# A change to a kernel

A Trainium2 kernel in Tile for eight cores. Each change is traced through the code before it is run; then its result is given, and at the end why.

## The inputs

From the reference program:

~~~python
kernel_name = 'mk_vit_tower_d1_tok_img256_r4_248e32'
~~~

The reference program's inputs, by name, type and shape, before any split over the cores:

~~~text
x: bfloat16 [32, 64, 64, 64]
L0_tok_ln_q_w: bfloat16 [64]
L0_tok_ln_q_b: bfloat16 [64]
L0_tok_Wq: bfloat16 [64, 64]
L0_tok_ln_kv_w: bfloat16 [64]
L0_tok_ln_kv_b: bfloat16 [64]
L0_tok_Wkv: bfloat16 [128, 64]
L0_tok_proj_w: bfloat16 [64, 64]
L0_tok_proj_b: bfloat16 [64]
L0_attn_Wx: bfloat16 [64, 128]
L0_attn_bx: bfloat16 [128]
L0_attn_Wbc: bfloat16 [64, 256]
L0_attn_bbc: bfloat16 [256]
L0_attn_Wd: bfloat16 [64, 128]
L0_attn_bd: bfloat16 [128]
L0_attn_Wy: bfloat16 [128, 64]
L0_attn_by: bfloat16 [64]
L0_ffn_w1s: bfloat16 [255, 64]
L0_ffn_b1s: bfloat16 [255]
L0_ffn_w2s: bfloat16 [255, 64, 64]
L0_ffn_b2s: bfloat16 [255, 64]
~~~

## The kernel

This version passes the check below. Lines that stand in the diff are not repeated here, as marked.

~~~python
import contextlib
import numpy as np
import ml_dtypes
import concourse.bass as bass
from concourse import mybir
BF = mybir.dt.bfloat16
F16 = mybir.dt.float16
F32 = mybir.dt.float32
I32 = mybir.dt.int32
ALU = mybir.AluOpType
ACTF = mybir.ActivationFunctionType
AX = mybir.AxisListType
PSUM = bass.MemoryType.PSUM
EPS = 1e-5
def input_shard_spec():
    return {"x": (("core_a", "core_b", "hbm"), None, None, None)}
def _pack(c, dt):
    names, off, arrs = {}, 0, []
    for k, v in c.items():
        v = v.reshape(128, -1)
        names[k] = (off, v.shape[1])
        off += v.shape[1]
        arrs.append(v)
    return names, np.concatenate(arrs, 1).astype(dt)
def _consts():
    c = {}
    c["ident"] = np.eye(128)
    c["id16"] = np.eye(128) / 16
    c["blk64"] = np.kron(np.eye(2), np.ones((64, 64))) / 64
    st = np.zeros((128, 2, 32))
    hs = np.zeros((128, 2, 32))
    sel = np.zeros((128, 2, 128))
    for v in range(2):
        for i in range(128):
            img, h = i // 64, (i % 64) // 8
            st[i, v, 16 * v + 8 * img:16 * v + 8 * img + 8] = 1.0 / 64
            hs[i, v, 16 * v + 8 * img + h] = 1.0
# ... lines 38 to 43 stand in the diff
    need = np.zeros((128, 1))
    lev = np.zeros((128, 3, 12))
    for l in range(128):
        lev[l, 1, 7] = 1
        lev[l, 2, 8 + l % 2] = 1
        lev[l, 2, 10 + (l // 4) % 2] = 1
        n = 127 + l
        while n > 0:
            par = (n - 1) // 2
            right = n == 2 * par + 2
            wl[par, l] = 1.0 if right else -1.0
            need[l] += right
            anc[l, par] = 1.0
            n = par
    for n in range(127):
        lev[n, 0, int(np.log2(n + 1))] = 1
    ex = np.zeros((128, 6, 128))
    for k in range(6):
        ex[64 + 2 * k, k, 0:64] = 1
        ex[65 + 2 * k, k, 64:128] = 1
    c["wl"], c["anc"], c["need"], c["lev"], c["ex"] = wl, anc, need, lev, ex
    c["one"] = np.ones((128, 129))
    bf = _pack(c, ml_dtypes.bfloat16)
    ki = np.arange(128)[:, None]
    h = {}
    h["tri"] = ki < ki.T
    h["starts"] = np.concatenate([ki < 2 * np.arange(64), ki < 8 * np.arange(16), ki < 16 * np.arange(8), ki < 64 * np.arange(2)], 1)
    h["ones"] = np.ones((128, 128))
    h["pk"] = ki + 128 * np.arange(8)
    h["iota"] = np.ones((128, 1)) * np.arange(1024)
    return bf, _pack(h, np.float16)
def compute(tc, ins, kp, wp, pp):
    nc = tc.nc
    V, S, G, T = nc.vector, nc.scalar, nc.gpsimd, nc.tensor
    (names, carr), (hnames, harr) = _consts()
    cd = nc.inline_tensor(carr, name="kconsts")
    hd = nc.inline_tensor(harr, name="khalf")
    I = lambda k: ins[k]
    def psum(shape, dt=F32):
        return pp.tile(shape, dt, name="bank")
    def bank():
        return pp.tile([128, 512], F32, name="bank")
    S.preload_act_table_set("natural_log_exp_and_others")
    CT = kp.tile([128, carr.shape[1]], BF, name="CT")
    CH = kp.tile([128, harr.shape[1]], F16, name="CH")
# ... lines 89 to 137 stand in the diff
    G.memset(w1n[:], 0.0)
    nc.sync.dma_start(out=w1n[0:127, 0, :], in_=I("L0_ffn_w1s")[0:127, :])
    nc.sync.dma_start(out=w1n[:, 1, :], in_=I("L0_ffn_w1s")[127:255, :])
    b1c = kp.tile([128, 2], BF, name="b1c")
    G.memset(b1c[:], 0.0)
    b1v = I("L0_ffn_b1s")[:].rearrange("(p o) -> p o", o=1)
    nc.sync.dma_start(out=b1c[0:127, 0:1], in_=b1v[0:127, :])
    nc.sync.dma_start(out=b1c[:, 1:2], in_=b1v[127:255, :])
    LB = kp.tile([128, 3, 76], BF, name="LB")
    G.memset(LB[:], 0.0)
    nc.sync.dma_start(out=LB[0:127, 0, 12:76], in_=I("L0_ffn_b2s")[0:127, :])
    nc.sync.dma_start(out=LB[:, 1, 12:76], in_=I("L0_ffn_b2s")[127:255, :])
    W2 = kp.tile([128, 170, 64], BF, name="W2")
    w2v = I("L0_ffn_w2s").rearrange("n d o -> d n o")
    for lv, base in ((0, 0), (2, 2), (4, 10), (6, 42)):
        n0, cnt = 2 ** lv - 1, 2 ** lv
        for q in range(2):
            nc.sync.dma_start(out=W2[0:64, base + q:base + 2 * cnt:2, :], in_=w2v[:, n0:n0 + cnt, :])
        nc.sync.dma_start(out=W2[64:128, base:base + 2 * cnt, :], in_=w2v[:, n0 + cnt:n0 + 3 * cnt, :])
    def colsum(nat, row, name, scale=None):
        t = kp.tile([128, 64], F32, name=name + "_f")
        V.tensor_tensor(t[:], nat[:], row[:], ALU.mult)
        s = kp.tile([128, 1], F32, name=name + "_s")
        V.tensor_reduce(s[:], t[:], AX.X, ALU.add)
        if scale is not None:
            V.tensor_scalar(s[:], s[:], scale, None, ALU.mult)
        return t, s
    def center(nat, w, scale, name):
        t, s = colsum(nat, w, name, 1.0 / 64)
        cb = kp.tile([128, 2, 64], F16, name=name + "_c")
        V.tensor_scalar(cb[:], t[:].unsqueeze(1).to_broadcast([128, 2, 64]), s[:, 0:1], scale, ALU.subtract, ALU.mult)
        return cb
    def dup(nat, name):
        cb = kp.tile([128, 2, 64], BF, name=name)
        G.tensor_copy(cb[:], nat.unsqueeze(1).to_broadcast([128, 2, 64]))
        return cb
    def dupT(cb):
# ... lines 175 to 187 stand in the diff
    WvT = bd(kvps, 64, 64, "WvT")
    PT = bd(dupT(dup(Pw[:], "Pw2")), 0, 64, "PT")
    _, vb = colsum(Wkv, lnkb, "vb")
    vbb = kp.tile([128, 1], BF, name="vbb")
    V.tensor_copy(vbb[:], vb[:])
    PTd = kp.tile([128, 2, 64], BF, name="PTd")
    G.tensor_copy(PTd[64:128], PT[64:128, 64:128].unsqueeze(1).to_broadcast([64, 2, 64]))
    c1p = psum([128, 1])
    T.matmul(c1p[:], PTd[64:128].rearrange("p a b -> p (a b)"), vbb[64:128, :], start=True, stop=True, tile_position=(64, 0))
    c1 = kp.tile([128, 1], F32, name="c1")
# ... lines 198 to 209 stand in the diff
    V.memset(onef[:], 1.0)
    def prep3():
        V.tensor_copy(b1f[:], b1c[:])
        V.tensor_copy(need[:], C("need"))
        V.tensor_copy(pk[:], H("pk"))
# ... lines 215 to 221 stand in the diff
    bw = lambda ap: ap.rearrange("p (a w) -> p a w", a=2).unsqueeze(2).to_broadcast([128, 2, 16, 16])
    def rstd_of(mean, ex2, n, nm, dt=F32):
        m2 = wp.tile([128, n], F32, name="m2" + nm)
        S.square(m2[:], mean)
        var = m2
        V.tensor_tensor(var[:], ex2, m2[:], ALU.subtract)
        V.tensor_scalar(var[:], var[:], 0.0, EPS, ALU.max, ALU.add)
        S.activation(var[:], var[:], ACTF.Ln)
# ... lines 230 to 235 stand in the diff
        Xv = X[pr][:].rearrange("p (a s w t) -> p a s w t", a=16, s=4, w=16, t=4)
        red = psum([128, 256])
        for n in range(16):
# ... lines 239 to 252 stand in the diff
        V.tensor_scalar(q[:], qt[:], qc[:, 0:1], None, ALU.add)
        d.update(redf=redf, q=q)
# ... lines 255 to 272 stand in the diff
        d.update(rk=rk, rkb=rkb)
    def k_part(pr):
        d = st8[pr]
        lg = bank()
        for j in range(8):
# ... lines 278 to 286 stand in the diff
    def sm_part(pr):
        d = st8[pr]
        L = wp.tile([128, 512], F32, name="L")
        V.tensor_tensor(L[:], d["lg"][:], d["rk"][:], ALU.mult)
        mx = wp.tile([128, 32], F32, name="mx")
        V.tensor_reduce(mx[:].rearrange("p (a w) -> p a w", a=2), L[:].rearrange("p (a n w) -> p a w n", a=2, n=16), AX.X, ALU.max)
        L2 = L
        V.tensor_tensor(anw(L2[:]), anw(L[:]), bw(mx[:]), ALU.subtract)
        e = wp.tile([128, 512], F16, name="e")
        S.activation(e[:], L2[:], ACTF.Exp)
        sm = psum([128, 32])
        for n in range(16):
            T.matmul(sm[:], C("ident"), anw(e[:])[:, :, n, :], start=(n == 0), stop=(n == 15))
        er = wp.tile([128, 512], F16, name="er")
        V.tensor_tensor(er[:], e[:], d["rkb"][:], ALU.mult)
        rsf = wp.tile([128, 32], F32, name="rsf")
        V.reciprocal(rsf[:], sm[:])
        rs = wp.tile([128, 32], F16, name="rs")
        V.tensor_copy(rs[:], rsf[:])
        at = wp.tile([128, 512], F16, name="at")
        V.tensor_tensor(anw(at[:]), anw(er[:]), bw(rs[:]), ALU.mult)
        d["at"] = at
    def v_part(pr):
        d = st8[pr]
        av = wp.tile([128, 4096], F16, name="av")
        at = d["at"]
        for j in range(8):
            vps, aps = bank(), bank()
# ... lines 315 to 321 stand in the diff
                S.copy(as_[:], aps[:])
                V.tensor_tensor(av[:, 512 * j:512 * j + 512], vs[:], as_[:], ALU.mult)
            else:
                V.tensor_tensor(av[:, 512 * j:512 * j + 512], aps[:], vs[:], ALU.mult)
        h1p = psum([128, 256])
        avv = av[:].rearrange("p (a n w) -> p a n w", a=16, n=16)
        for n in range(16):
            T.matmul(h1p[:], PT[:], avv[:, :, n, :], start=(n == 0), stop=(n == 15))
# ... lines 330 to 349 stand in the diff
            for i in range(2):
                T.matmul(p[:, i, :], WX[:, i, k, :], xl[:], start=True, stop=True)
            P.append(p[:].rearrange("p a b -> p (a b)"))
        Pd, Pb, Px, Pc = P
        E = wp.tile([128, 512], F32, name="E")
        S.activation(E[:], Pd, ACTF.Exp, bias=bcol[:, 3:4])
        G.tensor_scalar(E[:], E[:], 1e18, None, ALU.min)
        S.activation(E[:], E[:], ACTF.Ln, bias=onef[:, 0:1])
        A = wp.tile([128, 512], F32, name="A")
        S.activation(A[:], E[:], ACTF.Exp, scale=-1.0)
        xb = wp.tile([128, 512], F32, name="xb")
        S.activation(xb[:], Px, ACTF.Identity, bias=bcol[:, 0:1])
        V.scalar_tensor_tensor(xb[:], Pb, bcol[:, 1:2], xb[:], ALU.add, ALU.mult)
        V.tensor_scalar(E[:], A[:], -1.0, 1.0, ALU.mult, ALU.add)
        V.tensor_tensor(xb[:], xb[:], E[:], ALU.mult)
        for i in range(2):
            sl = slice(256 * i, 256 * i + 256)
# ... lines 367 to 386 stand in the diff
    OH = kp.tile([128, 1024], BF, name="OH")
# ... lines 388 to 419 stand in the diff
        cp = bank()
# ... lines 421 to 426 stand in the diff
    q_part(1)
    st_part(1)
    sm_part(0)
    k_part(1)
    v_part(0)
    prep3()
    sm_part(1)
# ... lines 434 to 446 stand in the diff
    offp = psum([128, 1])
    T.matmul(offp[:], H("tri"), CS[:, 1023:1024], start=True, stop=True)
    stp = psum([1, 90])
    T.matmul(stp[:], CS[:, 1023:1024], H("starts"), start=True, stop=True)
    offm = kp.tile([128, 1], F32, name="offm")
    V.tensor_scalar(offm[:], offp[:], -1.0, None, ALU.add)
    MS = kp.tile([128, 1024], F16, name="MS")
    slp = psum([128, 8])
    slot = kp.tile([128, 8], F32, name="slot")
    Pm = kp.tile([128, 8, 1024], BF, name="Pm")
# ... lines 457 to 481 stand in the diff
        for q in range(2):
            T.matmul(xp[q][0:76, :], XG[:, t, :], Pm[:, t, half(q)], start=(t == 0), stop=(t == 7))
    sf = kp.tile([1, 90], F32, name="sf")
    V.tensor_copy(sf[:], stp[:])
    kf = kp.tile([1, 90], F32, name="kf")
    V.tensor_scalar(kf[:], sf[:], 256.0, None, ALU.is_ge)
    V.scalar_tensor_tensor(kf[:], sf[:], 512.0, kf[:], ALU.is_ge, ALU.add)
    V.scalar_tensor_tensor(kf[:], sf[:], 768.0, kf[:], ALU.is_ge, ALU.add)
    iv = kp.tile([1, 2, 96], I32, name="iv")
    G.memset(iv[:], 0)
    G.tensor_copy(iv[:, 0, 0:88], sf[:, 0:88])
    V.scalar_tensor_tensor(iv[:, 1, 0:88], kf[:, 0:88], 256.0, sf[:, 0:88], ALU.mult, ALU.add)
    le = kp.tile([1, 3, 90], F32, name="le")
    for j in range(3):
        G.tensor_scalar(le[:, j, :], sf[:], 256.0 * (j + 1), None, ALU.is_le)
    ng = kp.tile([1, 4, 3], F32, name="ng")
    for f, (a, b) in enumerate(((0, 64), (64, 80), (80, 88), (88, 90))):
        V.tensor_reduce(ng[:, f, :], le[:, :, a:b], AX.X, ALU.add)
    ig = kp.tile([1, 4, 4], I32, name="ig")
    G.memset(ig[:], 0)
    V.tensor_scalar(ig[:, 0:2, 0:3], ng[:, 0:2], -1.0, 128.0, ALU.add, ALU.mult)
    V.tensor_scalar(ig[:, 2:4, 0:3], ng[:, 2:4], -1.0, 64.0, ALU.add, ALU.mult)
    XS = kp.tile([128, 1024], F16, name="XS")
    GS = kp.tile([128, 1024], F16, name="GS")
    for q in range(2):
        S.copy(GS[64:76, half(q)], xp[q][64:76, :])
        V.tensor_copy(XS[64:128, half(q)], xp[q][0:64, :])
        S.copy(XS[0:64, half(q)], xp[q][0:64, :])
    MK = kp.tile([128, 2, 1024], F16, name="MK")
    u_ = 0
    for c in range(6):
        for q in range(2):
            gb = bank()
            T.matmul(gb[:], C("ex")[64:76, 128 * c:128 * c + 128], GS[64:76, half(q)], start=True, stop=True, tile_position=(64, 0))
            if c >= 4:
                S.copy(MK[:, c - 4, half(q)], gb[:])
            elif q == 0:
                V.tensor_tensor(Z[:, c, half(q)], gb[:], XS[:, half(q)], ALU.mult)
            else:
# ... lines 521 to 528 stand in the diff
        T.matmul(sbp[:], H("ones"), MS[:, half(q)], start=True, stop=True)
        S.copy(SB[:, half(q)], sbp[:])
    Pi = kp.tile([128, 8, 1024], BF, name="Pi")
    def inverse():
        for k in range(8):
            V.tensor_scalar(Pi[:, k, :], SB[:], pk[:, k:k + 1], None, ALU.is_equal)
    return dict(h2b=h2b, Pi=Pi, Z=Z, W2=W2, iv=iv, ig=ig, MK=MK, C=C, inverse=inverse)
def windows(tc, d, mine, wk):
    nc = tc.nc
    V, S, T = nc.vector, nc.scalar, nc.tensor
    Z, W2, iv, ig, MK, C = d["Z"], d["W2"], d["iv"], d["ig"], d["MK"], d["C"]
    why = "prefix sums of token counts, at most 1024 tokens per core; group indices are counts"
    W2f = W2[:].rearrange("p n o -> p (n o)")
    def load(ap, mx):
        return nc.values_load_multi_w_load_instructions(ap, engines=[mybir.EngineType.PE], min_val=0, max_val=mx, skip_runtime_bounds_check_because=why)[1]
    def win(R, m, w, c, g0, s, o, first, last):
        T.matmul(R[0:m].rearrange("p a b -> p (a b)")[:, bass.ds(o, 256)], w, Z[:, c, bass.ds(s, 256)], start=first, stop=last, skip_group_check=True)
    with tc.tile_pool(name="psw", bufs=1, space=PSUM) as pw:
        RA = pw.tile([128, 4, 512], F32, name="RA")
        RB = pw.tile([128, 4, 512], F32, name="RB")
        g4, g3, g1 = (load(ig[0:1, f, :], mx) for f, mx in ((1, 15 * 128), (2, 7 * 64), (3, 64)))
        s2 = load(iv[0:1, 0, 64:88], 1024)
        o2 = load(iv[0:1, 1, 64:88], 1792)
        blk = lambda j: slice(256 * (j + 1), 256 * (j + 2))
        for j in range(3):
            T.matmul(RA[0:64, j + 1, 0:256], W2f[:, bass.ds(g1[j], 64)], Z[:, 0, blk(j)], start=True, stop=False)
            T.matmul(RA[0:64, j + 1, 0:256], W2f[:, bass.ds(g3[j] + 128, 64)], Z[:, 1, blk(j)], start=False, stop=True)
        for g in range(8):
            win(RA, 64, W2[:, g // 4, :], 0, g, s2[16 + g], o2[16 + g], True, False)
            win(RA, 64, W2[:, 2 + g, :], 1, g, s2[16 + g], o2[16 + g], False, True)
        for j in range(3):
            T.matmul(RB[:, j + 1, 0:256], W2f[:, bass.ds(g4[j] + 640, 128)], Z[:, 2, blk(j)], start=True, stop=True)
        for g in range(16):
            win(RB, 128, W2[:, 10 + 2 * g:12 + 2 * g, :].rearrange("p a b -> p (a b)"), 2, g, s2[g], o2[g], True, True)
        d["inverse"]()
        Q03 = wk.tile([64, 1024], F16, name="Q03")
        Q45 = wk.tile([128, 1024], F16, name="Q45")
        Q67 = wk.tile([128, 1024], F16, name="Q67")
        f2 = lambda ap: ap.rearrange("p (a b) -> p a b", b=256)
        for q in range(2):
            S.copy(f2(Q03[:, 512 * q:512 * q + 512]), RA[0:64, 2 * q:2 * q + 2, 0:256])
        g6 = load(ig[0:1, 0, :], 63 * 128)
        for j in range(3):
            T.matmul(RA[:, j + 1, 0:256], W2f[:, bass.ds(g6[j] + 2688, 128)], Z[:, 3, blk(j)], start=True, stop=True)
        for b0, b1 in ((0, 20), (20, 40), (40, 64)):
            s6 = load(iv[0:1, 0, b0:b1], 1024)
            o6 = load(iv[0:1, 1, b0:b1], 1792)
            for k in range(b1 - b0):
                g = b0 + k
                win(RA, 128, W2[:, 42 + 2 * g:44 + 2 * g, :].rearrange("p a b -> p (a b)"), 3, g, s6[k], o6[k], True, True)
        for q in range(2):
            sl = slice(512 * q, 512 * q + 512)
            V.tensor_tensor(f2(Q45[:, sl]), RB[:, 2 * q:2 * q + 2, 0:256], f2(MK[:, 1, sl]), ALU.mult)
        for q in range(2):
            sl = slice(512 * q, 512 * q + 512)
            V.tensor_tensor(f2(Q67[:, sl]), RA[:, 2 * q:2 * q + 2, 0:256], f2(MK[:, 0, sl]), ALU.mult)
    with tc.tile_pool(name="psx", bufs=1, space=PSUM) as px:
        tp = px.tile([128, 8, 64], F32, name="tp")
        FT = wk.tile([128, 8, 64], F16, name="FT")
        for k in range(8):
            sl = slice(128 * k, 128 * k + 128)
            T.matmul(tp[:, k, :], Q03[:, sl], C("ii")[0:64, :], start=True, stop=False)
            T.matmul(tp[:, k, :], Q45[:, sl], C("ii"), start=False, stop=False)
            T.matmul(tp[:, k, :], Q67[:, sl], C("ii"), start=False, stop=True)
        S.copy(FT[:, 0:4], tp[:, 0:4])
        V.tensor_copy(FT[:, 4:8], tp[:, 4:8])
# ... lines 595 to 601 stand in the diff
    out = outs[0]
    with tc.tile_pool(name="fo", bufs=1) as fp, tc.tile_pool(name="keep", bufs=1) as kp:
        mine = fp.tile([128, 512], BF, name="mine")
        every = fp.tile([128, 8, 512], BF, name="every")
        with contextlib.ExitStack() as es:
            ps = es.enter_context(tc.tile_pool(name="ps", bufs=8, space=PSUM))
            with tc.tile_pool(name="wk", bufs=2) as wp:
                e = compute(tc, ins, kp, wp, ps)
            lt = tc.tile_pool(name="lt", bufs=1)
            lt_ = lt.__enter__()
            d = route(tc, e, lt_, lt_, ps)
        windows(tc, d, mine, lt_)
        lt.__exit__(None, None, None)
        with tc.collective(replica_groups=[list(range(8))], shared_outs=[every[:]], sems=1) as cc:
# ... lines 616 to 622 stand in the diff
~~~

## The check

Each version is built for the chip and then run in the instruction-level simulator with its race detector on. The run must end, and the outputs must be finite and agree with the reference within bounds. A version can fail by a data race, a semaphore race, a deadlock, NaN or inf, wrong values, a read of memory that it has not written, or a refusal by the build. The simulator fills memory that was never written with NaN and refuses most reads of bytes that still belong to an earlier tile. Tile gives a tile its slot at its first write; tiles of one tag take their slots in the order in which the code first writes them, while other ready work may be reordered; a deadlock over slots is found when the kernel is built.

## Change 1, to the kernel above

~~~diff
--- before.py
+++ after.py
@@ -38,6 +38,7 @@
             for q in range(4):
                 sel[32 * q + 16 * v + 8 * img + h, v, i] = 1.0
     c["st"], c["hs"], c["sel"] = st, hs, sel
+    c["cen"] = np.eye(128) - c["blk64"]
     c["ii"] = np.concatenate([np.eye(64), np.eye(64)], 0)
     wl = np.zeros((128, 128))
     anc = np.zeros((128, 128))
@@ -89,49 +90,56 @@
     C = lambda k: CT[:, names[k][0]:names[k][0] + names[k][1]]
     H = lambda k: CH[:, hnames[k][0]:hnames[k][0] + hnames[k][1]]
     nearly = names["wl"][0]
-    nc.scalar.dma_start(out=CT[:, 0:nearly], in_=cd[:, 0:nearly])
     X = [kp.tile([128, 4096], BF, name="X%d" % pr) for pr in range(2)]
-    def xload(pr):
+    def xload(pr, q):
         src = I("x")[2 * pr:2 * pr + 2].rearrange("i c h w -> (i c) (h w)")
-        for q in range(2):
-            nc.sync.dma_start(out=X[pr][:, 2048 * q:2048 * q + 2048], in_=src[:, 2048 * q:2048 * q + 2048])
-    xload(0)
-    def bcload(key, n):
+        nc.sync.dma_start(out=X[pr][:, 2048 * q:2048 * q + 2048], in_=src[:, 2048 * q:2048 * q + 2048])
+    def bcload(eng, key, n):
         t = kp.tile([128, n], BF, name="bc_" + key)
-        nc.gpsimd.dma_start(out=t[:], in_=I(key)[:].partition_broadcast(128))
+        eng.dma_start(out=t[:], in_=I(key)[:].partition_broadcast(128))
         return t
     def nat2(src, name):
         t = kp.tile([128, 64], BF, name=name)
         nc.scalar.dma_start(out=t[0:64, :], in_=src)
         nc.scalar.dma_start(out=t[64:128, :], in_=src)
         return t
-    Wq = nat2(I("L0_tok_Wq")[:, :], "Wq")
     Wkv = kp.tile([128, 64], BF, name="Wkv")
     nc.scalar.dma_start(out=Wkv[:], in_=I("L0_tok_Wkv")[:, :])
-    Pw = nat2(I("L0_tok_proj_w")[:, :], "Pw")
-    lnqw, lnqb = bcload("L0_tok_ln_q_w", 64), bcload("L0_tok_ln_q_b", 64)
-    lnkw, lnkb = bcload("L0_tok_ln_kv_w", 64), bcload("L0_tok_ln_kv_b", 64)
+    xload(0, 0)
+    Wq = nat2(I("L0_tok_Wq")[:, :], "Wq")
+    lnqw = bcload(nc.scalar, "L0_tok_ln_q_w", 64)
+    lnkw = bcload(nc.gpsimd, "L0_tok_ln_kv_w", 64)
+    lnqb = bcload(nc.gpsimd, "L0_tok_ln_q_b", 64)
+    xload(0, 1)
+    nc.scalar.dma_start(out=CT[:, 0:nearly], in_=cd[:, 0:nearly])
+    lnkb = bcload(nc.gpsimd, "L0_tok_ln_kv_b", 64)
     pbc = kp.tile([128, 1], BF, name="pbc")
     for i in range(2):
         nc.gpsimd.dma_start(out=pbc[64 * i:64 * i + 64, :], in_=I("L0_tok_proj_b")[:].rearrange("(p o) -> p o", o=1))
-    xload(1)
+    Pw = kp.tile([128, 64], BF, name="Pw")
+    for i in range(2):
+        nc.sync.dma_start(out=Pw[64 * i:64 * i + 64, :], in_=I("L0_tok_proj_w")[:, :])
     WX = kp.tile([128, 2, 4, 128], BF, name="WX")
-    G.memset(WX[:], 0.0)
+    V.memset(WX[:], 0.0)
     for i in range(2):
         sl = slice(64 * i, 64 * i + 64)
         nc.sync.dma_start(out=WX[sl, i, 0, :], in_=I("L0_attn_Wx")[:, :])
         nc.sync.dma_start(out=WX[sl, i, 1:3, :], in_=I("L0_attn_Wbc")[:, :].rearrange("c (k n) -> c k n", k=2))
         nc.sync.dma_start(out=WX[sl, i, 3, :], in_=I("L0_attn_Wd")[:, :])
+    xload(1, 0)
+    xload(1, 1)
     col = lambda k, n: I(k)[:].rearrange("(k p) -> p k", p=n)
     bcolb = kp.tile([128, 4], BF, name="bcolb")
     nc.sync.dma_start(out=bcolb[:, 0:1], in_=col("L0_attn_bx", 128))
     for k in range(2):
         nc.sync.dma_start(out=bcolb[:, 1 + k:2 + k], in_=I("L0_attn_bbc")[128 * k:128 * k + 128].rearrange("(p o) -> p o", o=1))
     nc.sync.dma_start(out=bcolb[:, 3:4], in_=col("L0_attn_bd", 128))
-    Wy = kp.tile([128, 64], BF, name="Wy")
-    nc.sync.dma_start(out=Wy[:], in_=I("L0_attn_Wy")[:, :])
-    byr = kp.tile([1, 64], BF, name="byr")
-    nc.sync.dma_start(out=byr[:], in_=I("L0_attn_by")[:].rearrange("(o n) -> o n", o=1))
+    Wy = kp.tile([128, 2, 128], BF, name="Wy")
+    V.memset(Wy[:], 0.0)
+    byc = kp.tile([128, 1], BF, name="byc")
+    for i in range(2):
+        nc.sync.dma_start(out=Wy[:, i, 64 * i:64 * i + 64], in_=I("L0_attn_Wy")[:, :])
+        nc.sync.dma_start(out=byc[64 * i:64 * i + 64, :], in_=I("L0_attn_by")[:].rearrange("(p o) -> p o", o=1))
     nc.sync.dma_start(out=CT[:, nearly:], in_=cd[:, nearly:])
     nc.sync.dma_start(out=CH[:], in_=hd[:, :])
     w1n = kp.tile([128, 2, 64], BF, name="w1n")
@@ -175,13 +183,13 @@
         ps = psum([128, 128])
         T.matmul(ps[:], cb[:].rearrange("p a b -> p (a b)"), C("ident"), start=True, stop=True)
         return ps
-    def bd(ps, c0, c1, name):
-        o = kp.tile([128, 128], F16, name=name)
+    def bd(ps, c0, c1, name, dt=F16):
+        o = kp.tile([128, 128], dt, name=name)
         G.memset(o[:], 0.0)
         V.tensor_copy(o[0:64, 0:64], ps[0:64, c0:c0 + 64])
         S.copy(o[64:128, 64:128], ps[64:128, c1:c1 + 64])
         return o
-    WqT = bd(dupT(center(Wq, lnqw, 0.125, "wq")), 0, 64, "WqT")
+    WqT = bd(dupT(center(Wq, lnqw, 0.125, "wq")), 0, 64, "WqT", F32)
     _, qc = colsum(Wq, lnqb, "qb", 0.125)
     kvps = dupT(center(Wkv, lnkw, 1.0, "wkv"))
     WkT = bd(kvps, 0, 0, "WkT")
@@ -198,12 +206,19 @@
     V.tensor_tensor(c1[:], c1p[:], pbc[:], ALU.add)
     bcol = kp.tile([128, 4], F32, name="bcol")
     V.tensor_copy(bcol[:], bcolb[:])
-    identf = kp.tile([128, 128], F32, name="identf")
+    identf, blkf, cenf = (kp.tile([128, 128], F32, name=n + "f") for n in ("ident", "blk", "cen"))
+    G.tensor_copy(cenf[:], C("cen"))
+    G.tensor_copy(blkf[:], C("blk64"))
     G.tensor_copy(identf[:], C("ident"))
+    epsc = kp.tile([128, 1], F32, name="epsc")
+    V.memset(epsc[:], EPS)
+    byf = kp.tile([128, 1], F32, name="byf")
+    V.tensor_copy(byf[:], byc[:])
     b1f = kp.tile([128, 2], F32, name="b1f")
     need = kp.tile([128, 1], F32, name="need")
     pk = kp.tile([128, 8], F32, name="pk")
-    w1T = kp.tile([128, 256], BF, name="w1T")
+    w1T = kp.tile([128, 2, 2, 128], F32, name="w1T")
+    G.memset(w1T[:], 0.0)
     Z = kp.tile([128, 4, 1280], F16, name="Z")
     ones1 = C("one")[0:1, 0:128]
     onef = kp.tile([128, 1], F32, name="onef")
@@ -215,7 +230,9 @@
         V.tensor_copy(LB[:, :, 0:12], C("lev").rearrange("p (a b) -> p a b", a=3))
         for hf in range(2):
             ps = dupT(dup(w1n[:, hf, :], "w1d%d" % hf))
-            S.copy(w1T[:, 128 * hf:128 * hf + 128], ps[:])
+            for i in range(2):
+                sl = slice(64 * i, 64 * i + 64)
+                S.copy(w1T[sl, i, hf, :], ps[sl, :])
         G.memset(Z[:, :, 1024:1280], 0.0)
     xv = lambda t, j: t[:, 512 * j:512 * j + 512].rearrange("p (q w t) -> p q t w", q=8, w=16, t=4)
     anw = lambda ap: ap.rearrange("p (a n w) -> p a n w", a=2, n=16)
@@ -230,6 +247,18 @@
         r = wp.tile([128, n], dt, name="r" + nm)
         S.activation(r[:], var[:], ACTF.Exp, scale=-0.5)
         return r, var
+    def ln_stats(src):
+        cen = psum([128, 256])
+        T.matmul(cen[:], cenf[:], src[:], start=True, stop=True)
+        sq = wp.tile([128, 256], F32, name="sqc")
+        S.square(sq[:], cen[:])
+        vr = psum([128, 256])
+        T.matmul(vr[:], blkf[:], sq[:], start=True, stop=True)
+        lv = wp.tile([128, 256], F32, name="lv")
+        S.activation(lv[:], vr[:], ACTF.Ln, bias=epsc[:, 0:1])
+        r = wp.tile([128, 256], F32, name="lr")
+        S.activation(r[:], lv[:], ACTF.Exp, scale=-0.5)
+        return cen, r
     st8 = [dict() for _ in range(2)]
     def q_part(pr):
         d = st8[pr]
@@ -239,14 +268,9 @@
             T.matmul(red[:], C("id16"), Xv[:, :, n // 4, :, n % 4], start=(n == 0), stop=(n == 15))
         redf = wp.tile([128, 256], F32, name="redf")
         S.copy(redf[:], red[:])
-        redb = wp.tile([128, 2, 256], BF, name="redb")
-        V.tensor_copy(redb[:, 0, :], redf[:])
-        S.square(redb[:, 1, :], red[:])
-        st = psum([128, 2, 256])
-        T.matmul(st[:], C("blk64"), redb[:], start=True, stop=True)
-        rq, _ = rstd_of(st[:, 0, :], st[:, 1, :], 256, "q")
+        _, rq = ln_stats(redf)
         qp = psum([128, 256])
-        T.matmul(qp[:], WqT[:], redb[:, 0, :], start=True, stop=True)
+        T.matmul(qp[:], WqT[:], redf[:], start=True, stop=True)
         qt = wp.tile([128, 256], F32, name="qt")
         V.tensor_tensor(qt[:], qp[:], rq[:], ALU.mult)
         q = wp.tile([128, 256], BF, name="q")
@@ -255,18 +279,21 @@
     def st_part(pr):
         d = st8[pr]
         mean, ex2 = bank(), bank()
+        Xsq = wp.tile([128, 4096], BF, name="Xsq")
         for j in range(8):
             o = slice(32 * (j % 4), 32 * (j % 4) + 32)
             T.matmul(mean[o, :], C("st")[:, 32 * (j // 4):32 * (j // 4) + 32], xv(X[pr], j), start=(j < 4), stop=(j >= 4), tile_position=(0, o.start))
         for j in range(8):
             o = slice(32 * (j % 4), 32 * (j % 4) + 32)
-            xs = wp.tile([128, 512], BF, name="xs")
+            xs = Xsq[:, 512 * j:512 * j + 512]
             src = X[pr][:, 512 * j:512 * j + 512]
-            if j in (1, 4, 6):
-                S.square(xs[:], src)
+            if pr == 1 and j < 6:
+                G.tensor_tensor(xs, src, src, ALU.mult)
+            elif j % 3 == 1:
+                S.square(xs, src)
             else:
-                G.tensor_tensor(xs[:], src, src, ALU.mult)
-            T.matmul(ex2[o, :], C("st")[:, 32 * (j // 4):32 * (j // 4) + 32], xs[:].rearrange("p (q w t) -> p q t w", q=8, w=16, t=4), start=(j < 4), stop=(j >= 4), tile_position=(0, o.start))
+                V.tensor_tensor(xs, src, src, ALU.mult)
+            T.matmul(ex2[o, :], C("st")[:, 32 * (j // 4):32 * (j // 4) + 32], xs.rearrange("p (q w t) -> p q t w", q=8, w=16, t=4), start=(j < 4), stop=(j >= 4), tile_position=(0, o.start))
         rk, var = rstd_of(mean[:], ex2[:], 512, "k")
         rkb = wp.tile([128, 512], F16, name="rkb")
         S.activation(rkb[:], var[:], ACTF.Exp, scale=-0.5)
@@ -278,9 +305,9 @@
             o = slice(32 * (j % 4), 32 * (j % 4) + 32)
             kps = bank()
             T.matmul(kps[:], WkT[:], xv(X[pr], j), start=True, stop=True)
-            kb = wp.tile([128, 512], F16, name="kb")
+            kb = wp.tile([128, 512], F16, name="kb", bufs=4)
             S.copy(kb[:], kps[:])
-            prod = wp.tile([128, 512], F16, name="prod")
+            prod = wp.tile([128, 512], F16, name="prod", bufs=4)
             V.tensor_tensor(anw(prod[:]), anw(kb[:]), bw(d["q"][:, 32 * j:32 * j + 32]), ALU.mult)
             T.matmul(lg[o, :], C("hs")[:, 32 * (j // 4):32 * (j // 4) + 32], prod[:], start=(j < 4), stop=(j >= 4), tile_position=(0, o.start))
         d["lg"] = lg
@@ -315,7 +342,7 @@
             g = slice(32 * (j % 4), 32 * (j % 4) + 32)
             T.matmul(vps[:], WvT[:], xv(X[pr], j), start=True, stop=True)
             T.matmul(aps[:], C("sel")[g, 128 * (j // 4):128 * (j // 4) + 128], at[g, :], start=True, stop=True, tile_position=(g.start, 0))
-            vs = wp.tile([128, 512], F16, name="vs")
+            vs = wp.tile([128, 512], F16, name="vs", bufs=4)
             S.copy(vs[:], vps[:])
             if j % 4 == 3:
                 as_ = wp.tile([128, 512], F16, name="as")
@@ -330,20 +357,13 @@
         h1 = wp.tile([128, 256], F32, name="h1")
         V.scalar_tensor_tensor(h1[:], h1p[:], c1[:, 0:1], d["redf"][:], ALU.add, ALU.add)
         d["h1"] = h1
-    h2 = kp.tile([128, 8, 64], F32, name="h2")
+    h2r = kp.tile([64, 4, 256], F16, name="h2r")
     def s2_part(pr):
         d = st8[pr]
         h1 = d["h1"]
-        hb = wp.tile([128, 2, 256], BF, name="hb")
-        V.tensor_copy(hb[:, 0, :], h1[:])
-        S.square(hb[:, 1, :], h1[:])
-        st2 = psum([128, 2, 256])
-        T.matmul(st2[:], C("blk64"), hb[:], start=True, stop=True)
-        rh, _ = rstd_of(st2[:, 0, :], st2[:, 1, :], 256, "q")
-        xc = wp.tile([128, 256], F32, name="xc")
-        V.tensor_tensor(xc[:], h1[:], st2[:, 0, :], ALU.subtract)
+        cen, rh = ln_stats(h1)
         xl = wp.tile([128, 256], F16, name="xl")
-        V.tensor_tensor(xl[:], xc[:], rh[:], ALU.mult)
+        V.tensor_tensor(xl[:], cen[:], rh[:], ALU.mult)
         P = []
         for k in (3, 1, 0, 2):
             p = psum([128, 2, 256])
@@ -367,20 +387,13 @@
             V.tensor_tensor_scan(E[:, sl], A[:, sl], xb[:, sl], 0.0, ALU.mult, ALU.add)
         yb = wp.tile([128, 2, 256], F16, name="yb")
         V.scalar_tensor_tensor(yb[:].rearrange("p a b -> p (a b)"), Pc, bcol[:, 2:3], E[:], ALU.add, ALU.mult)
-        h2p = psum([128, 4, 64])
-        hT = psum([128, 2, 128])
-        for tt in range(2):
-            T.transpose(hT[:, tt, :], h1[:, tt::2], identf[:])
-        hTs = wp.tile([128, 2, 128], F32, name="hTs")
-        S.copy(hTs[:], hT[:])
+        h2p = psum([128, 256])
         for i in range(2):
-            for tt in range(2):
-                o = h2p[:, 2 * i + tt, :]
-                T.matmul(o, yb[:, i, tt::2], Wy[:], start=True, stop=False)
-                T.matmul(o, ones1, byr[:], start=False, stop=True)
-        V.tensor_tensor(h2[:, 4 * pr:4 * pr + 4, :].rearrange("p (i t) c -> p t i c", i=2), h2p[:].rearrange("p (i t) c -> p t i c", i=2), hTs[:].rearrange("p t (i c) -> p t i c", i=2), ALU.add)
-    xT = kp.tile([128, 1024], BF, name="xT")
-    XG = kp.tile([128, 8, 76], BF, name="XG")
+            T.matmul(h2p[:], Wy[:, i, :], yb[:, i, :], start=(i == 0), stop=(i == 1))
+        h2T = wp.tile([128, 256], F32, name="h2T")
+        V.scalar_tensor_tensor(h2T[:], h2p[:], byf[:, 0:1], h1[:], ALU.add, ALU.add)
+        d["h2T"] = h2T
+    XG = kp.tile([128, 8, 76], F16, name="XG")
     Bt = kp.tile([128, 1024], BF, name="Bt")
     AB = kp.tile([128, 2, 1024], BF, name="AB")
     GM = kp.tile([128, 2, 1024], BF, name="GM")
@@ -388,32 +401,14 @@
     CS = kp.tile([128, 1024], F16, name="CS")
     half = lambda q: slice(512 * q, 512 * q + 512)
     def f1_part(pr):
-        hv = h2[:, 4 * pr:4 * pr + 4, :]
-        s1 = wp.tile([128, 4], F32, name="s1")
-        V.tensor_reduce(s1[:], hv, AX.X, ALU.add)
-        V.tensor_scalar(s1[:], s1[:], 1.0 / 64, None, ALU.mult)
-        xn = wp.tile([128, 4, 64], F32, name="xn")
-        b3 = lambda t: t[:].unsqueeze(2).to_broadcast([128, 4, 64])
-        V.tensor_tensor(xn[:], hv, b3(s1), ALU.subtract)
-        sq = wp.tile([128, 4, 64], F32, name="sq")
-        S.square(sq[:], xn[:])
-        s2 = wp.tile([128, 4], F32, name="s2")
-        V.tensor_reduce(s2[:], sq[:], AX.X, ALU.add)
-        V.tensor_scalar(s2[:], s2[:], 1.0 / 64, EPS, ALU.mult, ALU.add)
-        S.activation(s2[:], s2[:], ACTF.Ln)
-        S.activation(s2[:], s2[:], ACTF.Exp, scale=-0.5)
-        V.tensor_tensor(xn[:], xn[:], b3(s2), ALU.mult)
-        HL = wp.tile([128, 4, 2, 64], BF, name="HL")
-        S.copy(HL[:, :, 0, :], xn[:])
-        V.tensor_tensor(HL[:, :, 1, :], xn[:], HL[:, :, 0, :], ALU.subtract)
-        ps = pp.tile([128, 512], BF, name="bank")
-        for t in range(4):
-            T.transpose(ps[:, 128 * t:128 * t + 128], HL[:, t].rearrange("p a b -> p (a b)"), C("ident"))
-        G.tensor_copy(XG[:, 4 * pr:4 * pr + 4, 0:64], HL[:, :, 0, :])
-        S.copy(xT[:, half(pr)], ps[:])
+        h2T = st8[pr]["h2T"]
+        cen, r = ln_stats(h2T)
+        xn = wp.tile([128, 256], F32, name="xn")
+        V.tensor_tensor(xn[:], cen[:], r[:], ALU.mult)
         for hf in range(2):
             sp = bank()
-            T.matmul(sp[:], w1T[:, 128 * hf:128 * hf + 128], xT[:, half(pr)], start=True, stop=True)
+            for i in range(2):
+                T.matmul(sp[:, 256 * i:256 * i + 256], w1T[:, i, hf, :], xn[:], start=True, stop=True)
             if hf == 0:
                 V.tensor_scalar(Bt[:, half(pr)], sp[:], b1f[:, 0:1], 0.0, ALU.add, ALU.is_gt)
             S.activation(AB[:, hf, half(pr)], sp[:], ACTF.Abs, bias=b1f[:, hf:hf + 1])
@@ -421,6 +416,17 @@
         T.matmul(cp[:], C("wl"), Bt[:, half(pr)], start=True, stop=True)
         V.tensor_scalar(OH[:, half(pr)], cp[:], need[:, 0:1], None, ALU.is_equal)
         V.tensor_tensor_scan(CS[:, half(pr)], OH[:, half(pr)], OH[:, half(pr)], 0.0 if pr == 0 else CS[:, 511:512], ALU.add, ALU.bypass)
+        return xn
+    def f2_part(pr, xn):
+        h2T = st8[pr]["h2T"]
+        for i in range(2):
+            G.tensor_copy(h2r[:, 2 * pr + i, :], h2T[64 * i:64 * i + 64, :])
+        ps = psum([128, 2, 2, 64])
+        for tt in range(2):
+            for i in range(2):
+                sl = slice(64 * i, 64 * i + 64)
+                T.transpose(ps[:, i, tt, :], xn[sl, tt::2], identf[sl, sl])
+        S.copy(XG[:, 4 * pr:4 * pr + 4, 0:64], ps[:].rearrange("p i t c -> p (i t) c"))
     q_part(0)
     st_part(0)
     k_part(0)
@@ -434,13 +440,16 @@
     s2_part(0)
     v_part(1)
     s2_part(1)
-    f1_part(0)
-    f1_part(1)
+    xn0 = f1_part(0)
+    f2_part(0, xn0)
+    xn1 = f1_part(1)
+    f2_part(1, xn1)
     return locals()
 def route(tc, e, kp, wp, pp):
     nc = tc.nc
     V, S, G, T = nc.vector, nc.scalar, nc.gpsimd, nc.tensor
-    AB, OH, CS, GM, LB, XG, h2, pk, Z, W2, C, H, half, psum, bank = (e[k] for k in "AB OH CS GM LB XG h2 pk Z W2 C H half psum bank".split())
+    AB, OH, CS, GM, LB, XG, h2r, pk, Z, W2, C, H, half, psum, bank = (e[k] for k in "AB OH CS GM LB XG h2r pk Z W2 C H half psum bank".split())
+    tcol = lambda t: slice(256 * (t // 2) + t % 2, 256 * (t // 2) + 256, 2)
     GA = kp.tile([128, 2, 1024], BF, name="GA")
     for hf in (1, 0):
         S.activation(GA[:, hf, :], AB[:, hf, :], ACTF.Gelu)
@@ -457,25 +466,19 @@
     for q in range(2):
         V.scalar_tensor_tensor(MS[:, half(q)], CS[:, half(q)], offm[:, 0:1], OH[:, half(q)], ALU.add, ALU.mult)
         for t in range(4 * q, 4 * q + 4):
-            T.matmul(slp[:, t:t + 1], MS[:, 128 * t:128 * t + 128], H("ones")[:, 0:1], start=True, stop=True)
+            T.matmul(slp[:, t:t + 1], MS[:, tcol(t)], H("ones")[:, 0:1], start=True, stop=True)
         V.tensor_copy(slot[:, 4 * q:4 * q + 4], slp[:, 4 * q:4 * q + 4])
     V.tensor_tensor(GM[:, 1, :], GA[:, 1, :], OH[:], ALU.mult)
     for q in range(2):
         rp = bank()
         T.matmul(rp[:], C("anc"), OH[:, half(q)], start=True, stop=True)
         V.tensor_tensor(GM[:, 0, half(q)], rp[:], GA[:, 0, half(q)], ALU.mult)
-    h2b = kp.tile([128, 8, 64], F32, name="h2b")
-    gps = []
-    for t4 in range(2):
-        gp = psum([128, 4, 76])
-        for t in range(4):
-            tt = 4 * t4 + t
-            ts_ = slice(128 * tt, 128 * tt + 128)
-            T.matmul(gp[:, t, :], OH[:, ts_], LB[:, 2, :], start=True, stop=False)
-            T.matmul(gp[:, t, :], GM[:, 0, ts_], LB[:, 0, :], start=False, stop=False)
-            T.matmul(gp[:, t, :], GM[:, 1, ts_], LB[:, 1, :], start=False, stop=True)
-        S.copy(XG[:, 4 * t4:4 * t4 + 4, 64:76], gp[:, :, 0:12])
-        gps.append(gp)
+    gp = psum([128, 8, 12])
+    for t in range(8):
+        T.matmul(gp[:, t, :], OH[:, tcol(t)], LB[:, 2, 0:12], start=True, stop=False)
+        T.matmul(gp[:, t, :], GM[:, 0, tcol(t)], LB[:, 0, 0:12], start=False, stop=False)
+        T.matmul(gp[:, t, :], GM[:, 1, tcol(t)], LB[:, 1, 0:12], start=False, stop=True)
+    S.copy(XG[:, :, 64:76], gp[:])
     xp = [bank(), bank()]
     for t in range(8):
         V.tensor_scalar(Pm[:, t, :], H("iota"), slot[:, t:t + 1], None, ALU.is_equal)
@@ -521,8 +524,14 @@
                 gbs = wp.tile([128, 512], F16, name="gbs")
                 S.copy(gbs[:], gb[:])
                 V.tensor_tensor(Z[:, c, half(q)], gbs[:], XS[:, half(q)], ALU.mult)
-    for t4 in range(2):
-        V.tensor_tensor(h2b[:, 4 * t4:4 * t4 + 4, :], gps[t4][:, :, 12:76], h2[:, 4 * t4:4 * t4 + 4, :], ALU.add)
+    h2b = kp.tile([128, 8, 64], F32, name="h2b")
+    hp = psum([128, 8, 64])
+    h2f = h2r[:].rearrange("p a b -> p (a b)")
+    for t in range(8):
+        T.matmul(hp[:, t, :], GM[:, 0, t::8], LB[:, 0, 12:76], start=True, stop=False)
+        T.matmul(hp[:, t, :], GM[:, 1, t::8], LB[:, 1, 12:76], start=False, stop=False)
+        T.matmul(hp[:, t, :], h2f[:, t::8], C("ii")[0:64, :], start=False, stop=True)
+    S.copy(h2b[:], hp[:])
     SB = kp.tile([128, 1024], F16, name="SB")
     for q in range(2):
         sbp = bank()
@@ -595,7 +604,7 @@
         up = px.tile([128, 8, 64], F32, name="up")
         for t in range(8):
             for k in range(8):
-                T.matmul(up[:, t, :], d["Pi"][:, k, 128 * t:128 * t + 128], FT[:, k, :], start=(k == 0), stop=(k == 7))
+                T.matmul(up[:, t, :], d["Pi"][:, k, t::8], FT[:, k, :], start=(k == 0), stop=(k == 7))
         V.tensor_tensor(mine[:].rearrange("p (t c) -> p t c", t=8), up[:], d["h2b"][:], ALU.add)
 def kernel(tc, ins, outs):
     nc = tc.nc
@@ -616,7 +625,7 @@
             (recv,) = cc.sems
             cc.remote_dma_broadcast_einops(every[:], mine[:], remote_sem=recv, repeat="R p f -> S p R f")
             cc.wait_inc(recv, 16, acquire=[every[:]])
-        ov = out.rearrange("(r b) (p t) c -> p r b (t c)", r=8, t=2)
-        ev = every[:].rearrange("p r (b tc) -> p r b tc", b=4)
+        ov = out.rearrange("(r b) (q t) c -> (b q) r (t c)", r=8, t=8)
+        ev = every[:]
         for r in range(4):
             (nc.sync if r % 2 else nc.scalar).dma_start(out=ov[:, 2 * r:2 * r + 2], in_=ev[:, 2 * r:2 * r + 2])
~~~

### Trace

1. Hunks in order.
- Constant `cen` joins CT.
- Loads are reordered and split over the sync, scalar and gpsimd queues. `WX` is cleared by Vector, `Wy` becomes a [128,2,128] block form, and `byc` replaces `byr`.
- `bd` gains a dtype, and `WqT` is F32.
- `cenf`, `blkf`, `epsc`, `byf` are new, and `w1T` becomes F32 [128,2,2,128].
- `prep3` fills the diagonal blocks of `w1T`.
- `ln_stats` is new, with two "bank" tiles.
- `q_part` uses it. `st_part` gets `Xsq`. `kb`, `prod` and `vs` get 4 buffers.
- `s2_part` ends in `h2T`, with channels on partitions.
- `f1_part` is rewritten, and `f2_part` writes `h2r` and `XG` through four transposes into one PSUM tile.
- `route` uses `tcol`, one `gp` and a later `hp`. `Pi` is read with `t::8`, and the output view changes.

2. Are all new names written before they are read? `cenf` and `blkf` are copied from C("cen") and C("blk64"), whose columns precede "wl", so the early `CT[:, 0:nearly]` load covers them. `epsc` gets `V.memset`, and `byf` gets both 64-row halves of `byc`. `Wy` is memset, then each i writes its 64 columns. `w1T` is memset by `G.memset(w1T[:], 0.0)` before `S.copy(w1T[sl, i, hf, :], ps[sl, :])`. Tile orders these pairs, so no byte is missing.

3. Is the LayerNorm right? `cen` is the identity minus 1/64 blocks, so `cenf` times src gives x minus the mean of its image's 64 channels. Squaring and `blkf` give the variance, then exp(-0.5 ln(var+EPS)). The diagonal 1-1/64 is exact in BF. In `q_part` the mean-centred weight serves as before, with `redf` F32 against `WqT` F32. Vector ops take one PSUM input each (`cen`, `h2p`). This closes.

4. Do the token indices agree? Column 256*img+n is now natural order, with img = 2*pr+i from `sp[:, 256 * i:256 * i + 256]`. `tcol(0)` is 0,2,..,254; `tcol(3)` is 257,259,..,511; `tcol(7)` is 769,..,1023. XG's tile index is 4*pr+2*i+tt, so t=3 is img 1, parity 1: a match. At the output, p and t mean column 8p+t in `GM[:, 0, t::8]`, `h2f[:, t::8]` and `Pi[:, k, t::8]`. The view `(b q) r (t c)` gives 256b+8q+t with p=32b+q, which equals 8p+t. The strides merge, since 32*8 = 256. Values agree.

5. Does the h2 path hold? `yb` [128,256] for i goes through `Wy[:, i, :]`, which is nonzero only in output rows 64i to 64i+63, and the two matmuls accumulate. `byf` and `h1` are then added. `G.tensor_copy(h2r[:, 2 * pr + i, :], h2T[64 * i:64 * i + 64, :])` reads SBUF only; at i=1 it moves partitions 64..127 to 0..63. Whether Pool takes different start partitions in and out, the Trainium skill does not say outright. The printed lines give no failure there.

6. Can slots run out? The "bank" tag has 8. `s2_part` first-writes cen, vr, four P tiles and h2p; cen and vr are read before or beside the P tiles without waiting on a later bank. `route` holds offp, stp, slp, rp, gp and two xp; stp is read by `sf` without needing another bank. Rotating tiles `redf`, `h1`, `h2T` live for two pairs with two buffers. `xn0` is used by `f2_part(0, xn0)` before `f1_part(1)`. No cycle appears.

7. Does space grow badly? `Xsq` is 8192 bytes times 2 in place of `xs` at 2048, and the three 4-buffer tags add 6 KiB. Against that, several tiles go. A rough sum of the printed tiles stays below 208 KiB.

8. Do the new accumulation groups damage one another? `hp` has eight column groups in one 2 KiB bank, each started and finished before the next, so clearing the bits at a later `start=True` costs a finished group nothing. `gp` is alike. The K=64 `h2f` matmul shares array rows 0..63 with its K=128 neighbours.

9. What do the transposes in `f2_part` do to the bank? `ps = psum([128, 2, 2, 64])` is 256 F32, 1024 bytes: one bank. The loop issues four, in this order: tt=0,i=0 with `xn[0:64, 0::2]` and `identf[0:64, 0:64]`; tt=0,i=1 with `xn[64:128, 0::2]` and `identf[64:128, 64:128]`; tt=1,i=0; tt=1,i=1. The first contracts over array rows 0..63, the second over rows 64..127, so consecutive ones lie in different row tiles. Each writes [128,64], all four quadrants, at bytes 0..255, then 512..767, then 256..511, then 768..1023 of the same bank.

10. Does anything hold the second until the first has drained? All four are TensorE instructions with no semaphore between them, and no printed operation separates them. The Trainium skill's tensor-engine page says matmuls in distinct row groups run concurrently, a few ns apart. Completion order by program does not stop their writes from overlapping in time.

11. Do the disjoint columns excuse it? The PSUM page of the Trainium skill says different row tiles may not access one bank at the same time, that software must keep them apart, and that such writes raise the collision error or give wrong sums. Tile gives two TensorE instructions queue order only, which is not enough across row tiles. The removed code transposed `h1[:, tt::2]` over all 128 rows, so it had one row tile. The row-tiled writes `aps`, `gb` and `c1p` each have a bank of their own. The suspicion stands.

12. Is there a competing earlier failure? The transposes name no tile position, while other reads starting at partition 64 do (`tile_position=(64, 0)`). Whether the builder derives it from the start partition is not printed, so a refusal is possible but not shown. Weighing: arithmetic, indices and slots close, while the bank shared by rows 0..63 and 64..127 in `f2_part` is met on every schedule. The forecast is a PSUM bank conflict between those transposes.

Verdict before the run: it fails with a data race (chance of passing: 22 in 100).

### Result

The version failed with a data race.

~~~text
concourse.bass_interp.WorkerRaceCondition: Worker process crashed during simulation: 1 (exit code 1), 2 (exit code 1), 3 (exit code 1), 4 (exit code 1), 5 (exit code 1), 6 (exit code 1), 7 (exit code 1), 8 (exit code 1)
Worker 1 raised bass_rust.PsumBankConflict: PSUM bank conflict (core 0): PE WRITE(bank_878) and the earlier PE WRITE(bank_878) both use PSUM bank 4, partitions 0-31, and nothing orders them: the earlier instruction is PE instruction #455 and engine PE is only synchronized with PE instructions through #450. PSUM collision: two Tensor Engine matmuls from different row tiles (stationary operands at SBUF partitions 0 and 64, tiling mode 64x128) write the same PSUM bank quadrant (partitions 0-127 and 0-127) without ordering. The PE array runs different row tiles of one tiling mode concurrently; on  [cut]
Prior Instruction I-879 :  PE Matmult out=[dt.float32@bank_878_set:[[256, 128], [1, 64]]] in=[dt.float32@identf_241_set:[[128, 64], [1, 64]], dt.float32@xn_861_set:[[256, 64], [2, 128]]] start_tensor_calc=True stop_tensor_calc=True is_transpose=True tile_size=(64, 128) tile_position=(0, 0)  layer=timed_kernel
Current Instruction I-880 :  PE Matmult out=[dt.float32@bank_878_set+128:[[256, 128], [1, 64]]] in=[dt.float32@identf_241_set+8256:[[128, 64], [1, 64]], dt.float32@xn_861_set+16384:[[256, 64], [2, 128]]] start_tensor_calc=True stop_tensor_calc=True is_transpose=True tile_size=(64, 128) tile_position=(64, 0)  layer=timed_kernel
Prior Instruction Traceback:
File "kernel.py", line 618, in kernel
e = compute(tc, ins, kp, wp, ps)
File "kernel.py", line 444, in compute
f2_part(0, xn0)
File "kernel.py", line 428, in f2_part
T.transpose(ps[:, i, tt, :], xn[sl, tt::2], identf[sl, sl])
Current Instruction Traceback:
File
~~~

## Trying a fix

Steps 9 to 11 found it: in `f2_part`, I-879 (PE #455, stationary partition 0) and I-880 (partition 64), tiling mode 64x128, write `bank_878` in PSUM bank 4; PE is ordered only through #450. The collision text is cut. One full-height row tile per transpose is needed.

~~~diff
--- before.py
+++ after.py
@@ -422,10 +422,8 @@
         for i in range(2):
             G.tensor_copy(h2r[:, 2 * pr + i, :], h2T[64 * i:64 * i + 64, :])
-        ps = psum([128, 2, 2, 64])
+        ps = psum([128, 2, 128])
         for tt in range(2):
-            for i in range(2):
-                sl = slice(64 * i, 64 * i + 64)
-                T.transpose(ps[:, i, tt, :], xn[sl, tt::2], identf[sl, sl])
-        S.copy(XG[:, 4 * pr:4 * pr + 4, 0:64], ps[:].rearrange("p i t c -> p (i t) c"))
+            T.transpose(ps[:, tt, :], xn[:, tt::2], identf[:])
+        S.copy(XG[:, 4 * pr:4 * pr + 4, 0:64].rearrange("p (i t) c -> p t i c", i=2), ps[:].rearrange("p t (i c) -> p t i c", i=2))
     q_part(0)
     st_part(0)
~~~

Both transposes now span 128 rows, so queue order suffices. Column 64*i+c of parity tt still reaches XG tile 4*pr+2*i+tt. The tile stays 1024 bytes in one bank, so slots do not change. Remaining risks are the four-dimensional copy, which resembles the removed `h2` write, and faults hidden later: the partition-moving Pool copy into `h2r`, the K=64 matmul in `hp`, or F16 rounding. Chance of passing: 82 in 100.

The patched version passed the check.

The run confirms that the bank conflict is gone and that no fault hidden behind it shows; the patched version was not run on a chip. The patch is a cure and gives up only the split of each transpose by image half. "One full-height row tile per transpose is needed" is too strong: a PSUM tile for each `i` would also keep the row tiles in separate banks.

## Why change 1 failed

The rule that decides the case is in the message and in the Trainium skill's PSUM page: different row tiles may not write one bank quadrant at the same time. Before the change, the `HL` and `h1` transposes spanned all 128 partitions, so each was in one full-height row tile and queue order was enough.

A chip would be harmed too: that page records a collision error, or silently wrong sums for very narrow writes, for such pairs. This kernel on a chip: not run.

The trace in hindsight. The forecast was right. Steps 9 to 11 decided it.

Step 12's doubt, that the builder might refuse a transpose without a tile position, is settled: the message shows that the builder derived one. Step 5's doubt about Pool moving partitions 64..127 to 0..63 rested on a guess; the patched version keeps that copy, and passed.

Step 7 rested on a rough sum.

To carry over. When a full-height transpose or matmul is split into pieces whose operands start at different partitions, check whether any two pieces with no wait or explicit drain between them write the same PSUM bank and quadrants: different row tiles of one tiling mode then need separate banks, or a wait or an explicit drain, even for disjoint columns.
